# A change to a kernel

A Trainium2 kernel in raw Bass. Each change is traced through the code before it is run; then its result is given, and at the end why.

## The inputs

From the reference program:

~~~python
kernel_name = 'mk_gps_d2_gnn_r16_280b8b'
~~~

The reference program's inputs, by name, type and shape:

~~~text
x: float32 [3125, 256]
src: int32 [50000]
dst: int32 [50000]
edge_type_8: int32 [50000]
L0_gnn_W: float32 [8, 256, 256]
L0_gnn_attn_src: float32 [8, 32]
L0_gnn_attn_dst: float32 [8, 32]
L0_mix_W_qkv: float32 [256, 384]
L0_mix_W_out: float32 [128, 256]
L0_mix_b_out: float32 [256]
L0_ffn_Wr: float32 [256, 8]
L0_ffn_W1s: float32 [256, 1024]
L0_ffn_b1s: float32 [1024]
L0_ffn_W2s: float32 [1024, 256]
L0_ffn_b2s: float32 [256]
L0_ffn_W1p: float32 [8, 256, 1024]
L0_ffn_b1p: float32 [8, 1024]
L0_ffn_W2p: float32 [8, 1024, 256]
L0_ffn_b2p: float32 [8, 256]
L1_gnn_W1: float32 [256, 256]
L1_gnn_b1: float32 [256]
L1_gnn_W2: float32 [256, 256]
L1_gnn_att_src: float32 [256]
L1_gnn_att_dst: float32 [256]
L1_gnn_b2: float32 [256]
L1_mix_w_qkv: float32 [256, 768]
L1_mix_b_qkv: float32 [768]
L1_mix_norm_g: float32 [256]
L1_mix_norm_b: float32 [256]
L1_mix_w_fc1: float32 [256, 768]
L1_mix_b_fc1: float32 [768]
L1_mix_w_fc2: float32 [768, 256]
L1_mix_b_fc2: float32 [256]
L1_ffn_attention_mask: float32 [8, 1, 1, 256]
L1_ffn_wr: float32 [256, 1]
L1_ffn_br: float32 [1]
L1_ffn_w1: float32 [256, 1024]
L1_ffn_b1: float32 [1024]
L1_ffn_w2: float32 [1024, 256]
L1_ffn_b2: float32 [256]
~~~

## The kernel

This version passes the check below. Parts that the changes do not touch are left out, as marked.

~~~python
import itertools
from contextlib import ExitStack, contextmanager
import concourse.bass as bass
from concourse import mybir
ALU = mybir.AluOpType
ACT = mybir.ActivationFunctionType
AX = mybir.AxisListType
F32 = mybir.dt.float32
I32 = mybir.dt.int32
U32 = mybir.dt.uint32
P = 128
N = 3125
D = 256
DC = D // P
NT = (N + P - 1) // P
NP = NT * P
TAIL = N - (NT - 1) * P
U = 5
assert NT % U == 0
CREDIT = 5
# ... lines 21 to 24 left out
def before(u, slots, unroll=U):
    d = 1
    while ((u - d) % unroll) % slots != u % slots:
        d += 1
    return d
def earlier(i, u, slots, unroll=U):
    mine = [v for v in range(unroll) if v % slots == u % slots]
    return i * len(mine) + mine.index(u)
@contextmanager
def stage(nc, *names):
    here = next(STAGES)
    sems = [nc.alloc_semaphore(f"{n}_{here}") for n in names]
    with nc.Block() as block:
        yield (block, *sems)
    nc.clear_and_free_semaphores(sems)
    nc.all_engine_barrier()
class Mem:
    def __init__(self, nc):
        self.nc, self.ctx = nc, ExitStack()
    def __enter__(self):
        return self
    def __exit__(self, *a):
        return self.ctx.__exit__(*a)
    def sb(self, name, shape, dt=F32):
        return self.ctx.enter_context(self.nc.sbuf_tensor(name, shape, dt))
    def ps(self, name, shape, dt=F32):
        return self.ctx.enter_context(self.nc.psum_tensor(name, shape, dt))
def constants(nc, c, x, x_in):
    with Mem(nc) as m, stage(nc, "x_zeroed", "x_loaded", "iotas", "chain") as (block, x_zeroed, x_loaded, iotas, chain):
        part = c.part
        @block.gpsimd
        def _(pool):
            pool.iota(c.iota[:], [[1, P]], 0, 0, allow_small_or_imprecise_dtypes=True)
            pool.iota(part[:], [[0, 1]], 0, 1, allow_small_or_imprecise_dtypes=True)
            pool.iota(c.head[:], [[P, DC], [-D0, H0]], 0, 1, allow_small_or_imprecise_dtypes=True)
            pool.iota(c.token[:], [[P, NT]], 0, 1, allow_small_or_imprecise_dtypes=True).then_inc(iotas, 1)
        @block.sync
        def _(sp):
            full = (NT - 1) * P
            sp.dma_start(x[:, 0:NT - 1, :], x_in[0:full].rearrange("(t p) d -> p t d", p=P)).then_inc(x_loaded, 16)
            sp.wait_ge(x_zeroed, 1)
            sp.dma_start(x[0:TAIL, NT - 1, :], x_in[full:N]).then_inc(x_loaded, 16)
            sp.wait_ge(x_loaded, 32)
# ... lines 68 to 81 left out
        self.part = m.sb("part", [P, 1])
        self.iota = m.sb("iota", [P, P])
# ... lines 84 to 86 left out
        self.token = m.sb("token", [P, NT])
        self.valid = m.sb("valid", [P, NT])
        self.mask = m.sb("mask", [P, NT])
        self.ones = m.sb("ones", [P, P])
        self.ident = m.sb("ident", [P, P])
def layer_norm(nc, tag, c, x, xnt, xn=None, gain=None, bias=None):
    with Mem(nc) as m, stage(nc, *(tag + n for n in (
# ... lines 94 to 99 left out
        turn = m.ps(tag + "turn", [P, U, 512])
# ... lines 101 to 178 left out
def weights0(nc, c, a, cat):
    with Mem(nc) as m, stage(nc, "w_loaded", "av_loaded", "kv_loaded", "blocked", "turned", "kept", "scored") as (
# ... lines 181 to 184 left out
        turn = m.ps("turn0", [P, 2, 512])
        score = m.ps("score0", [P, DC, R0, 2 * H0])
        @block.sync
        def _(sp):
            sp.dma_start(w[:], a["L0_gnn_W"].rearrange("r o f -> (r o) f").rearrange("(q p) f -> p q f", p=P)).then_inc(w_loaded, 16)
            for s, n in enumerate(("attn_src", "attn_dst")):
                sp.dma_start(av[:, s, :], a["L0_gnn_" + n].rearrange("h d -> (h d)").rearrange("(k p) -> p k", p=P),
                             allow_slow_non_contiguous=True).then_inc(av_loaded, 16)
            sp.dma_start(cat[:, :, CK:COLS0], a["L0_mix_W_qkv"].rearrange("(k p) j -> p k j", p=P)[:, :, P:3 * P]).then_inc(kv_loaded, 16)
            sp.wait_ge(kv_loaded, 16)
# ... lines 195 to 225 left out
        def _(act):
            for r in range(R0):
                act.wait_ge(turned, r + 1)
                act.copy(cat[:, :, r * D:(r + 1) * D], turn[:, r % 2, :].rearrange("p (k o) -> p k o", k=DC)).then_inc(kept, 1)
def project0(nc, c, xnt, cat, values, source_scores, target, keys, vals):
    nb = len(CHUNKS0)
    with Mem(nc) as m, stage(nc, "staged", "used", "multiplied", "by_act", "by_dve", "stored0", "stored1", "zeroed") as (
            block, staged, used, multiplied, by_act, by_dve, stored0, stored1, zeroed):
        stored = (stored0, stored1)
# ... lines 235 to 241 left out
        def _(pool):
            with pool.Fori(0, NT // U) as i:
                for u in range(U):
                    t = i * U + u
                    pool.wait_ge(used, t - before(u, 2) + 1 + CREDIT)
                    pool.tensor_copy(slot[:, u % 2], xnt[:, :, bass.ts(t, P)]).then_inc(staged, 1)
# ... lines 248 to 303 left out
def linear_attention0(nc, c, a, keys, vals, g):
    scale = 32 ** -0.5
    with Mem(nc) as m, stage(nc, "loaded", "dve_did", "pe_did", "act_did", "exped") as (
# ... lines 307 to 314 left out
        inv = m.sb("inv0", [P, P])
# ... lines 316 to 318 left out
        turn = m.ps("mt0", [P, 512])
        rows = m.ps("mr0", [P, 512])
# ... lines 321 to 325 left out
        def _(sp):
            sp.dma_start(wq[:], a["L0_mix_W_qkv"].rearrange("(k p) j -> p k j", p=P)[:, :, 0:P]).then_inc(loaded, 16)
            sp.dma_start(wo[:], a["L0_mix_W_out"]).then_inc(loaded, 16)
# ... lines 329 to 351 left out
        def _(act):
            act.wait_ge(pe_did, 3)
            act.copy(wqt[:], turn[:, P:P + DC * P].rearrange("p (k f) -> p k f", k=DC)).then_inc(act_did, 1)
            act.wait_ge(dve_did, 5)
            act.activation(keys[:], keys[:], ACT.Exp).then_inc(exped, 1)
# ... lines 357 to 383 left out
        def _(pool):
            with pool.Fori(0, NT // U) as i:
                for u in range(U):
                    t = i * U + u
                    pool.wait_ge(multiplied, t - before(u, 2) + 1 + CREDIT)
                    pool.tensor_copy(slot[:, u % 2], xnt[:, :, bass.ts(t, P)]).then_inc(staged, 1)
# ... lines 390 to 401 left out
        def _(dve):
            dve.sem_inc(added, CREDIT)
            with dve.Fori(0, NT // U) as i:
                for u in range(U):
                    t = i * U + u
                    dve.wait_ge(multiplied, t + 1 + CREDIT)
                    dve.tensor_tensor(x[:, t, :], x[:, t, :], acc[:, u % 2, 0:D], ALU.add).then_inc(added, 1)
E = 50000
BLK = 256
NB = (E + BLK - 1) // BLK
G = NB + NT - 1
K2 = BLK // P
HALF = G // 2
# ... lines 415 to 417 left out
BH = NB // 2
# ... lines 419 to 424 left out
        self.step = m.sb("e_step", [HALF, 2, BLK])
        self.back = m.sb("e_back", [HALF, 2, BLK])
        self.first = m.sb("e_first", [HALF, 2, BLK])
        self.last = m.sb("e_last", [HALF, 2, BLK])
# ... lines 429 to 432 left out
def find_groups(nc, c, a, e, packed, tiles):
    with Mem(nc) as m, stage(nc, "zeroed", "loaded", "iotas", "packed", "stored", "counted", "chain",
# ... lines 435 to 441 left out
        cnt = m.sb("g_cnt", [BH, NT + 1])
# ... lines 443 to 450 left out
        cum = m.sb("g_cum", [P, NT])
        base = m.sb("g_base", [P, NT])
        base2 = m.sb("g_base2", [P, NT])
        gid = m.sb("g_gid", [P, 2])
# ... lines 455 to 461 left out
        row = m.sb("g_row", [P, 2], I32)
        tilei = m.sb("g_tilei", [P, 2], I32)
        got = m.sb("g_got", [HALF, 2, BLK], I32)
# ... lines 465 to 474 left out
        runs = m.sb("g_runs", [HALF, 2])
        rep = m.sb("g_rep", [HALF, 2, 3, H0])
        rows = m.sb("g_rows", [H0, 3, G])
# ... lines 478 to 481 left out
        turn = m.ps("g_turn", [P, 4, 512])
        trow = m.ps("g_trow", [P, 3, 512])
        @block.sync
        def _(sp):
# ... lines 486 to 497 left out
            for h in range(2):
                sp.dma_start(tiles[0, h * HALF:(h + 1) * HALF].rearrange("(g a) -> g a", a=1), tilei[0:HALF, h:h + 1],
                             allow_slow_non_contiguous=True).then_inc(tiles_out, 16)
# ... lines 501 to 504 left out
        def _(pool):
            pool.iota(gid[:], [[HALF, 2]], 0, 1, allow_small_or_imprecise_dtypes=True)
            pool.iota(tid[:], [[1, NT]], 0, 0, allow_small_or_imprecise_dtypes=True).then_inc(iotas, 1)
            pool.wait_ge(stored, 32)
            pool.wait_ge(chain, 17)
            for h in range(2):
                pool.indirect_dma_start(got[:, h, :], None, packed, bass.IndirectOffsetOnAxis(row[0:HALF, h:h + 1], 0)).then_inc(fetched, 16)
# ... lines 512 to 537 left out
        def _(dve):
            done = [0]
            def link(ins):
                done[0] += 1
                ins.then_inc(chain, 1)
                dve.wait_ge(chain, done[0])
# ... lines 544 to 594 left out
            for h in range(2):
                ins = dve.tensor_scalar(loc[:, h], f[:, 1, h], tile128[0:HALF, h:h + 1], None, ALU.add)
# ... lines 597 to 630 left out
def edge_scores(nc, tag, c, e, index, table, heads, target, by_relation, scores):
    width = R0 * heads if by_relation else 2
    with Mem(nc) as m, stage(nc, "indexed", "hot", "turned", "hot_kept", "matched", "chosen", "reduced", "summed", "scored",
# ... lines 634 to 636 left out
        rows = m.sb(tag + "rows", [P, U, K2, heads])
        one = m.sb(tag + "one", [P, 2, K2, P])
# ... lines 639 to 641 left out
        tot = m.sb(tag + "tot", [P, K2, heads])
        rid = m.sb(tag + "rid", [P, R0, heads])
        turn = m.ps(tag + "turn", [P, 2, K2, 256])
# ... lines 645 to 727 left out
def segment_softmax(nc, tag, c, e, heads, channels, scores):
    step = 512 // BLK
    pairs = [(h, q) for h in range(2) for q in range(0, channels, step)]
    with Mem(nc) as m, stage(nc, "turned", "kept", "scanned", "ends", "ends_turned", "rows", "carried", "carry_turned",
# ... lines 732 to 742 left out
        turn = m.ps(tag + "turn", [P, 4, 512])
# ... lines 744 to 839 left out
def aggregate(nc, tag, c, e, index, table, heads, weights, extra, acc):
    wide = D + extra
    with Mem(nc) as m, stage(nc, "indexed", "hot", "weighted", "ones", "multiplied", "added", "zeroed", "begun",
# ... lines 843 to 845 left out
        rows = m.sb(tag + "rows", [P, U, K2, D])
        one = m.sb(tag + "one", [P, 2, K2, P])
        msg = m.sb(tag + "msg", [P, 2, K2, wide]) if weights is not None else None
        part = m.ps(tag + "part", [P, 2, 512])
# ... lines 850 to 859 left out
        def _(act):
            act.wait_ge(zeroed, 1)
            with act.Fori(0, G // U) as i:
                for u in range(U):
                    g = i * U + u
                    act.wait_ge(added, g - U + 1 + CREDIT)
                    act.copy(idx[:, u, :], index[:, :, bass.ts(g, 1)].squeeze(2)).then_inc(indexed, 1)
# ... lines 867 to 883 left out
        def _(dve):
            if weights is not None:
                dve.memset(msg[:], 1.0)
            dve.memset(acc[:], 0.0).then_inc(zeroed, 1)
            dve.wait_ge(zeroed, 1)
            dve.sem_inc(added, CREDIT)
            def prepare(i, u):
                g = i * U + u
                dve.wait_ge(multiplied, g - before(u, 2) + 1 + CREDIT)
# ... lines 893 to 909 left out
            with dve.Fori(0, G // U) as i:
                for u in range(U):
# ... lines 912 to 918 left out
                    dve.wait_ge(added, g + CREDIT)
                    dve.tensor_tensor(acc[:, tile, :], acc[:, tile, :], part[:, u % 2, 0:wide], ALU.add).then_inc(added, 1)
def finish_attention0(nc, acc, x, degree):
    with Mem(nc) as m, stage(nc, "chain") as (block, chain):
        den = m.sb("f0_den", [P, NT, H0])
        inv = m.sb("f0_inv", [P, NT, H0])
        @block.vector
        def _(dve):
# ... lines 927 to 929 left out
            dve.reciprocal(inv[:], den[:]).then_inc(chain, 1)
            dve.wait_ge(chain, 2)
            v = acc[:, 0:NT, 0:D].rearrange("p t (h d) -> p t h d", h=H0)
            dve.tensor_tensor(v, v, inv[:].unsqueeze(3).broadcast_to([P, NT, H0, D0]), ALU.mult).then_inc(chain, 1)
            dve.wait_ge(chain, 3)
            dve.tensor_tensor(x[:], x[:], acc[:, 0:NT, 0:D], ALU.add)
def project(nc, tag, c, xnt, w, width, out, bias=None, masked=0):
    with Mem(nc) as m, stage(nc, "staged", "multiplied", "kept", "biased") as (block, staged, multiplied, kept, biased):
# ... lines 938 to 940 left out
        def _(pool):
            with pool.Fori(0, NT // U) as i:
                for u in range(U):
                    t = i * U + u
                    pool.wait_ge(multiplied, t - before(u, 2) + 1 + CREDIT)
                    pool.tensor_copy(slot[:, u % 2], xnt[:, :, bass.ts(t, P)]).then_inc(staged, 1)
        @block.tensor
        def _(pe):
            pe.sem_inc(multiplied, CREDIT)
            with pe.Fori(0, NT // U) as i:
                for u in range(U):
                    t = i * U + u
                    pe.wait_ge(staged, t + 1)
                    pe.wait_ge(kept, t - before(u, 2) + 1 + CREDIT)
# ... lines 955 to 961 left out
        def _(dve):
            dve.sem_inc(kept, CREDIT)
            with dve.Fori(0, NT // U) as i:
                for u in range(U):
                    t = i * U + u
                    dve.wait_ge(multiplied, t + 1 + CREDIT)
                    if masked:
                        last = dve.tensor_scalar(out[:, t, 0:masked], acc[:, u % 2, 0:masked], c.valid[:, bass.ts(t, 1)], None, ALU.mult)
                    if masked < width:
                        last = dve.tensor_copy(out[:, t, masked:width], acc[:, u % 2, masked:width])
# ... lines 972 to 978 stand in the diff
        inv = m.sb("r_inv", [P, NT])
        rw = m.sb("r_rw", [P, NT, NX])
# ... lines 981 to 988 stand in the diff
        @block.scalar
        def _(act):
            act.wait_ge(chain, 2)
            act.activation(logits[:], logits[:], ACT.Exp).then_inc(exped, 1)
        @block.vector
        def _(dve):
            done = [0]
            def link(ins):
                done[0] += 1
                ins.then_inc(chain, 1)
                dve.wait_ge(chain, done[0])
# ... lines 1000 to 1003 left out
            link(dve.reciprocal(inv[:], total[:]))
            link(dve.tensor_tensor(rw[:], logits[:], wide(inv[:]), ALU.mult))
            for n in range(2):
                link(dve.tensor_reduce(best[:, n], rw[:], AX.X, ALU.max))
                link(dve.tensor_tensor(same[:], rw[:], wide(best[:, n]), ALU.is_equal))
                link(dve.scalar_tensor_tensor(out=place[:], in0=same[:], scalar=-TOP_BIG, in1=numbers, op0=ALU.mult, op1=ALU.add))
                link(dve.tensor_reduce(first[:], place[:], AX.X, ALU.min))
                link(dve.tensor_scalar(first[:], first[:], TOP_BIG, None, ALU.add))
                link(dve.tensor_tensor(one[:, n], wide(first[:]), numbers, ALU.is_equal))
                if n == 0:
# ... lines 1014 to 1110 stand in the diff
        def _(sp):
            for dst, src in pairs:
                sp.dma_start(dst, src, allow_slow_non_contiguous=True).then_inc(loaded, 16)
            sp.wait_ge(loaded, 16 * len(pairs))
def row_of(v):
    return v.rearrange("(a d) -> a d", a=1)
def columns_of(v):
    return v.rearrange("(k p) -> p k", p=P)
def turn_tokens(nc, tag, c, x, xt):
    with Mem(nc) as m, stage(nc, "staged", "turned", "kept") as (block, staged, turned, kept):
        slot = m.sb(tag + "slot", [P, 2, D])
        turn = m.ps(tag + "turn", [P, 2, 512])
        @block.vector
        def _(dve):
            with dve.Fori(0, NT // U) as i:
                for u in range(U):
                    t = i * U + u
                    dve.wait_ge(turned, t - before(u, 2) + 1 + CREDIT)
                    dve.tensor_copy(slot[:, u % 2, :], x[:, t, :]).then_inc(staged, 1)
        @block.tensor
        def _(pe):
            pe.sem_inc(turned, CREDIT)
            with pe.Fori(0, NT // U) as i:
                for u in range(U):
                    t = i * U + u
                    pe.wait_ge(staged, t + 1)
                    pe.wait_ge(kept, t - before(u, 2) + 1 + CREDIT)
                    for k in range(DC):
                        last = pe.transpose(turn[:, u % 2, k * P:(k + 1) * P], slot[:, u % 2, k * P:(k + 1) * P], c.ident[:])
                    last.then_inc(turned, 1)
        @block.scalar
        def _(act):
            act.sem_inc(kept, CREDIT)
            with act.Fori(0, NT // U) as i:
                for u in range(U):
                    t = i * U + u
                    act.wait_ge(turned, t + 1 + CREDIT)
                    act.copy(xt[:, :, bass.ts(t, P)], turn[:, u % 2, 0:D].rearrange("p (k t) -> p k t", k=DC)).then_inc(kept, 1)
def source_table1(nc, h, degree, dinv, table):
    with Mem(nc) as m, stage(nc, "chain", "rooted", "stored") as (block, chain, rooted, stored):
        deg, root, r0, r1, r2, r3 = (m.sb("d_" + n, [P, NT]) for n in ("deg", "root", "r0", "r1", "r2", "r3"))
        @block.scalar
        def _(act):
            act.wait_ge(chain, 1)
            act.activation(root[:], deg[:], ACT.Sqrt).then_inc(rooted, 1)
        @block.vector
        def _(dve):
# ... lines 1158 to 1169 left out
            dve.tensor_tensor(h[:], h[:], dinv[:].unsqueeze(2).broadcast_to([P, NT, D]), ALU.mult).then_inc(chain, 1)
        @block.sync
        def _(sp):
            sp.wait_ge(chain, 7)
            sp.dma_start(table.rearrange("(t p) d -> p t d", p=P), h[:]).then_inc(stored, 16)
            sp.wait_ge(stored, 16)
def finish_gcn(nc, acc, h, dinv, bias):
    with stage(nc, "chain") as (block, chain):
        @block.vector
        def _(dve):
            dve.tensor_tensor(h[:], h[:], acc[:, 0:NT, :], ALU.add).then_inc(chain, 1)
            dve.wait_ge(chain, 1)
            dve.tensor_tensor(h[:], h[:], dinv[:].unsqueeze(2).broadcast_to([P, NT, D]), ALU.mult).then_inc(chain, 1)
            dve.wait_ge(chain, 2)
            dve.tensor_tensor(h[:], h[:], bias[:].unsqueeze(1).broadcast_to([P, NT, D]), ALU.add).then_inc(chain, 1)
            dve.wait_ge(chain, 3)
            dve.tensor_scalar(h[:], h[:], 0.0, None, ALU.max)
def tables2(nc, h, att, tmp, target, source_scores, table):
    with Mem(nc) as m, stage(nc, "chain", "stored") as (block, chain, stored):
# ... lines 1189 to 1191 left out
        def _(dve):
            dve.memset(target[:, NT, :], 0.0)
            for s in range(2):
                if s:
                    dve.wait_ge(chain, 2)
                dve.tensor_tensor(tmp[:, 0:NT, 0:D], h[:], att[:, s, :].unsqueeze(1).broadcast_to([P, NT, D]), ALU.mult).then_inc(chain, 1)
                dve.wait_ge(chain, 2 * s + 1)
                dve.tensor_reduce(sc[:, s, :], tmp[:, 0:NT, 0:D], AX.X, ALU.add).then_inc(chain, 1)
# ... lines 1200 to 1205 left out
        def _(sp):
            sp.dma_start(table.rearrange("(t p) d -> p t d", p=P), h[:]).then_inc(stored, 16)
            sp.wait_ge(chain, 4)
            sp.dma_start(source_scores.rearrange("(t p) a -> p (t a)", p=P), sc[:, 0, :], allow_slow_non_contiguous=True).then_inc(stored, 16)
            sp.wait_ge(stored, 32)
def finish_gat(nc, acc, h, degree, bias, x):
    with Mem(nc) as m, stage(nc, "chain") as (block, chain):
        some, n, inv_n, own, own2, own3, own4, den, den2, inv = (
            m.sb("fg_" + k, [P, NT]) for k in ("some", "n", "inv_n", "own", "own2", "own3", "own4", "den", "den2", "inv"))
        @block.vector
        def _(dve):
            done = [0]
            def link(ins):
                done[0] += 1
                ins.then_inc(chain, 1)
                dve.wait_ge(chain, done[0])
            def wide(v):
                return v[:].unsqueeze(2).broadcast_to([P, NT, D])
# ... lines 1224 to 1238 left out
def channel_attention1(nc, c, kv, wq, bq, g, bias):
    with Mem(nc) as m, stage(nc, "dve_did", "pe_did", "exped") as (block, dve_did, pe_did, exped):
# ... lines 1241 to 1249 left out
        inv = m.sb("c_inv", [P, DC])
        attt = m.sb("c_attt", [P, DC, P])
        acc = m.ps("c_acc", [P, DC, 512])
        turn = m.ps("c_turn", [P, 512])
# ... lines 1254 to 1279 left out
        def _(act):
            act.wait_ge(dve_did, 4)
            act.activation(att[:], att[:], ACT.Exp).then_inc(exped, 1)
# ... lines 1283 to 1313 left out
def select_top(nc, c, w, weights_row, gate):
    with Mem(nc) as m, stage(nc, "chain", "stored", "loaded", "counted", "turned") as (
            block, chain, stored, loaded, counted, turned):
        wide = m.sb("k_wide", [P, NP])
        above = m.sb("k_above", [P, NP])
        clean, cnt, low, cand, ind, scan, excl, pos, pos2, early, less, tie, sel = (
            m.sb("k_" + n, [P, NT]) for n in ("clean", "cnt", "low", "cand", "ind", "scan", "excl", "pos", "pos2", "early", "less", "tie", "sel"))
        best = m.sb("k_best", [P, 1])
# ... lines 1322 to 1324 left out
        tri = m.sb("k_tri", [P, P])
# ... lines 1326 to 1329 left out
        def _(sp):
            sp.wait_ge(chain, 2)
            sp.dma_start(weights_row.rearrange("a (t p) -> p (a t)", p=P), clean[:], allow_slow_non_contiguous=True).then_inc(stored, 16)
            sp.wait_ge(stored, 16)
            sp.dma_start(wide[:], weights_row.broadcast_to([P, NP])).then_inc(loaded, 16)
        @block.tensor
        def _(pe):
            pe.wait_ge(chain, 5)
            pe.transpose(tp[0:1, 0:P], best[:], c.ident[:]).then_inc(turned, 1)
            pe.wait_ge(chain, 6)
            pe.matmul(bp[:, 0:1], c.ones[0:1, :], edge1[:], start=True, stop=True).then_inc(turned, 1)
            pe.wait_ge(chain, 10)
            pe.matmul(pp[:, 0, 0:NT], tri[:], ind[:], start=True, stop=True)
            pe.matmul(pp[:, 1, 0:NT], c.ones[:], ind[:], start=True, stop=True).then_inc(turned, 1)
        @block.vector
        def _(dve):
            done = [0]
            def link(ins):
                done[0] += 1
                ins.then_inc(chain, 1)
                dve.wait_ge(chain, done[0])
            link(dve.tensor_tensor(low[:], w, c.valid[:], ALU.mult))
            link(dve.tensor_tensor(clean[:], low[:], c.mask[:], ALU.add))
            dve.wait_ge(loaded, 16)
            with dve.Fori(0, NT // U) as i:
                for u in range(U):
                    t = i * U + u
                    dve.wait_ge(counted, t + 1)
                    dve.tensor_scalar(above[:], wide[:], clean[:, bass.ts(t, 1)], 0.0, ALU.is_gt, ALU.add,
                                      accum_out=cnt[:, bass.ts(t, 1)]).then_inc(counted, 1)
# ... lines 1360 to 1363 left out
            dve.wait_ge(turned, 1)
            link(dve.tensor_reduce(edge1[:], tp[0:1, 0:P], AX.X, ALU.max))
            dve.wait_ge(turned, 2)
# ... lines 1367 to 1370 left out
            dve.wait_ge(turned, 3)
# ... lines 1372 to 1380 left out
        def _(act):
            act.sem_inc(counted, 1)
# ... lines 1383 to 1385 left out
        def _(dve):
            dve.tensor_tensor(x[:], x[:], y[:], ALU.add)
def store(nc, x, out):
    with stage(nc, "stored") as (block, stored):
        @block.sync
        def _(sp):
            full = (NT - 1) * P
            sp.dma_start(out[0:full].rearrange("(t p) d -> p t d", p=P), x[:, 0:NT - 1, :]).then_inc(stored, 16)
            sp.dma_start(out[full:N], x[0:TAIL, NT - 1, :]).then_inc(stored, 16)
            sp.wait_ge(stored, 32)
def debug(nc, name, ap, shape):
    with stage(nc, name + "_d") as (block, s):
        t = nc.dram_tensor(name, shape, F32).ap()
        @block.sync
        def _(sp):
            sp.dma_start(t, ap).then_inc(s, 16)
            sp.wait_ge(s, 16)
# ... lines 1403 to 1408 stand in the diff
    weights_row = nc.dram_tensor("weights_row", [1, NP], F32).ap()
    values = nc.dram_tensor("values0", [R0 * NP, D], F32).ap()
    source_scores = nc.dram_tensor("source_scores0", [R0 * NP, H0], F32).ap()
    with Mem(nc) as m:
        c = Consts(m)
        x = m.sb("x", [P, NT, D])
        xnt = m.sb("xnt", [P, DC, NP])
# ... lines 1416 to 1421 stand in the diff
            debug(nc, "dbg_first", e.first[:], [HALF, 2, BLK])
            debug(nc, "dbg_last", e.last[:], [HALF, 2, BLK])
            debug(nc, "dbg_cont", e.cont[:], [H0, G + 1])
            debug(nc, "dbg_through", e.through[:], [H0, G + 2])
            return
        layer_norm(nc, "ln0_", c, x, xnt)
        with Mem(nc) as m0:
            target = m0.sb("target0", [P, NT + 1, R0 * H0])
            with Mem(nc) as m1:
                cat = m1.sb("cat0", [P, DC, COLS0])
                keys = m1.sb("keys0", [P, NT, P])
# ... lines 1433 to 1440 left out
            with Mem(nc) as m1:
                scores = m1.sb("scores0", [P, K2, G, H0])
                acc = m1.sb("acc_0", [P, NT + 1, D + H0 + 1])
                edge_scores(nc, "es0_", c, e, e.value_row, source_scores, H0, target, True, scores)
                if DEBUG == 3:
                    debug(nc, "dbg_s", scores[:], [P, K2, G, H0])
                segment_softmax(nc, "sm0_", c, e, H0, H0, scores)
                if DEBUG == 3:
                    debug(nc, "dbg_w", scores[:], [P, K2, G, H0])
                aggregate(nc, "ag0_", c, e, e.value_row, values, H0, scores, H0 + 1, acc)
                finish_attention0(nc, acc, x, degree)
                if DEBUG == 3:
# ... lines 1453 to 1470 stand in the diff
        with Mem(nc) as m0:
            h = m0.sb("h1", [P, NT, D])
            dinv = m0.sb("dinv", [P, NT])
            with Mem(nc) as m1:
                xn = m1.sb("xn1", [P, NT, D])
                layer_norm(nc, "ln2_", c, x, xnt, xn)
                with Mem(nc) as m2:
                    w1 = m2.sb("gw1", [P, DC, D])
                    load(nc, (w1[:], a["L1_gnn_W1"].rearrange("(k p) d -> p k d", p=P)))
                    project(nc, "p1_", c, xnt, w1, D, h)
# ... lines 1481 to 1510 left out
            with Mem(nc) as m1:
                w2 = m1.sb("gw2", [P, DC, D])
# ... lines 1513 to 1528 left out
                    debug(nc, "dbg_x2", x[:], [P, NT, D])
        with Mem(nc) as m0:
            xn = m0.sb("xn2", [P, NT, D])
            wr = m0.sb("wr2", [P, DC, 1])
            br = m0.sb("br2", [1, 1])
            w = m0.sb("w2", [P, NT, 1])
            gate = m0.sb("gate2", [P, NT, 1])
            load(nc, (wr[:], a["L1_ffn_wr"].rearrange("(k p) e -> p k e", p=P)), (br[:], row_of(a["L1_ffn_br"])))
            layer_norm(nc, "ln4_", c, x, xnt, xn)
            project(nc, "pw_", c, xnt, wr, 1, w, br)
            select_top(nc, c, w[:, :, 0], weights_row, gate)
# ... lines 1540 to 1546 stand in the diff
    "L0_mix_" + n for n in ("W_qkv", "W_out", "b_out")] + [
    "L0_ffn_" + n for n in ("Wr", "W1s", "b1s", "W2s", "b2s", "W1p", "b1p", "W2p", "b2p")] + [
    "L1_gnn_" + n for n in ("W1", "b1", "W2", "att_src", "att_dst", "b2")] + [
    "L1_mix_" + n for n in ("w_qkv", "b_qkv", "norm_g", "norm_b", "w_fc1", "b_fc1", "w_fc2", "b_fc2")] + [
    "L1_ffn_" + n for n in ("wr", "br", "w1", "b1", "w2", "b2")]
def kernel(**inputs):
    import numpy as _np
    import concourse.bacc as _bacc
    from concourse import mybir as _mybir
    from concourse.bass_utils import run_bass_kernel_spmd as _run
    nc = _bacc.Bacc("TRN2", target_bir_lowering=False, num_devices=1)
# ... lines 1558 to 1566 left out
~~~

## The check

Each version is built for the chip and then run in the instruction-level simulator with its race detector on. The run must end, and the outputs must be finite and agree with the reference within bounds. A version can fail by a data race, a semaphore race, a deadlock, NaN or inf, wrong values, a read of memory that it has not written, or a refusal by the build. The simulator fills memory that was never written with NaN and refuses most reads of bytes that still belong to an earlier tile. The race detector takes semaphore waits and drains, with what follows from them, as order. Queue order serves between TensorE's matmuls and transposes, except in the row-tile case below; on another engine it does not order a compute instruction's write after an earlier compute instruction's read, whatever the distance. It also counts as data races, when nothing orders them, two engines on one PSUM bank and 32-partition quadrant, reads included; two matmuls from different row tiles of one tiling mode into one bank and quadrant; and two Pool instructions in which different Q7 cores both read or both write the same 16 partitions, the cores being counted from each operand's start partition. A wait on an engine's compute instruction covers its earlier compute instructions. Most reads of SBUF or PSUM bytes last written under another tensor's name are refused, padding included.

## Change 1, to the kernel above

~~~diff
--- before.py
+++ after.py
@@ -972,7 +972,7 @@
                     last.then_inc(kept, 1)
 NX = 8
 TOP_BIG = 1.0e6
-def route(nc, c, logits, gate):
+def route(nc, c, logits, one, best):
     with Mem(nc) as m, stage(nc, "chain", "exped") as (block, chain, exped):
         top = m.sb("r_top", [P, NT])
         total = m.sb("r_total", [P, NT])
@@ -981,8 +981,6 @@
         same = m.sb("r_same", [P, NT, NX])
         place = m.sb("r_place", [P, NT, NX])
         first = m.sb("r_first", [P, NT])
-        one = m.sb("r_one", [P, 2, NT, NX])
-        best = m.sb("r_best", [P, 2, NT])
         def wide(v):
             return v.unsqueeze(2).broadcast_to([P, NT, NX])
         numbers = c.iota[:, 0:NX].unsqueeze(1).broadcast_to([P, NT, NX])
@@ -1014,97 +1012,260 @@
                     link(dve.scalar_tensor_tensor(out=rw[:], in0=one[:, 0], scalar=-4.0, in1=rw[:], op0=ALU.mult, op1=ALU.add))
             link(dve.tensor_tensor(total[:], best[:, 0], best[:, 1], ALU.add))
             link(dve.reciprocal(inv[:], total[:]))
-            link(dve.tensor_tensor(best[:], best[:], inv[:].unsqueeze(1).broadcast_to([P, 2, NT]), ALU.mult))
+            dve.tensor_tensor(best[:], best[:], inv[:].unsqueeze(1).broadcast_to([P, 2, NT]), ALU.mult)
+GM = 256
+NG = 2 * N // GM + NX
+NSLOT = NG * GM
+assert NG % 2 == 0
+def place_tokens(nc, c, one, slots, expert):
+    with Mem(nc) as m, stage(nc, "chain", "summed") as (block, chain, summed):
+        tri = m.sb("pl_tri", [P, P])
+        cnt = m.sb("pl_cnt", [P, NT, NX])
+        keep = m.sb("pl_keep", [P, NX, NT])
+        tot = m.sb("pl_tot", [P, NX, NT])
+        cum = m.sb("pl_cum", [P, NX, NT])
+        ng1, ng2, cumg, base, gid = (m.sb("pl_" + n, [P, NG]) for n in ("ng1", "ng2", "cumg", "base", "gid"))
+        ngi = m.sb("pl_ngi", [P, NX], I32)
+        pos = m.sb("pl_pos", [P, NX, NT])
+        mine = m.sb("pl_mine", [P, 2, NT, NX])
+        row = m.sb("pl_row", [P, 2, NT])
+        spare = m.sb("pl_spare", [P, 2, NT])
+        less = m.sb("pl_less", [P, NG, NX])
+        ps = m.ps("pl_ps", [P, 2, 512])
+        @block.tensor
+        def _(pe):
+            pe.wait_ge(chain, 3)
+            flat = cnt[:].rearrange("p t e -> p (t e)")
+            pe.matmul(ps[:, 0, 0:NT * NX], tri[:], flat, start=True, stop=True)
+            pe.matmul(ps[:, 1, 0:NT * NX], c.ones[:], flat, start=True, stop=True).then_inc(summed, 1)
+        @block.vector
+        def _(dve):
+            done = [0]
+            def link(ins):
+                done[0] += 1
+                ins.then_inc(chain, 1)
+                dve.wait_ge(chain, done[0])
+            link(dve.tensor_scalar(tri[:], c.iota[:], c.part[:, 0:1], None, ALU.is_gt))
+            link(dve.tensor_tensor(cnt[:], one[:, 0], one[:, 1], ALU.add))
+            link(dve.tensor_tensor(cnt[:], cnt[:], c.valid[:].unsqueeze(2).broadcast_to([P, NT, NX]), ALU.mult))
+            link(dve.memset(keep[:], 1.0))
+            link(dve.memset(keep[:, :, 0:1], 0.0))
+            dve.wait_ge(summed, 1)
+            link(dve.tensor_copy(tot[:], ps[:, 1, 0:NT * NX].rearrange("p (t e) -> p e t", e=NX)))
+            link(dve.tensor_tensor_scan(cum[:].rearrange("p e t -> p (e t)"), keep[:].rearrange("p e t -> p (e t)"),
+                                        tot[:].rearrange("p e t -> p (e t)"), 0.0, ALU.mult, ALU.add))
+            link(dve.tensor_scalar(ng1[:, 0:NX], cum[:, :, NT - 1], float(GM - 1), None, ALU.add))
+            link(dve.tensor_copy(ngi[:], ng1[:, 0:NX]))
+            link(dve.tensor_scalar(ngi[:], ngi[:], GM.bit_length() - 1, None, ALU.arith_shift_right))
+            link(dve.tensor_copy(ng2[:, 0:NX], ngi[:]))
+            link(dve.tensor_tensor_scan(cumg[:, 0:NX], c.ones[:, 0:NX], ng2[:, 0:NX], 0.0, ALU.mult, ALU.add))
+            link(dve.tensor_tensor(base[:, 0:NX], cumg[:, 0:NX], ng2[:, 0:NX], ALU.subtract))
+            link(dve.tensor_scalar(base[:, 0:NX], base[:, 0:NX], float(GM), None, ALU.mult))
+            link(dve.tensor_tensor(pos[:], cum[:], tot[:], ALU.subtract))
+            link(dve.tensor_tensor(pos[:], pos[:], base[:, 0:NX].unsqueeze(2).broadcast_to([P, NX, NT]), ALU.add))
+            link(dve.tensor_tensor(pos[:], pos[:], ps[:, 0, 0:NT * NX].rearrange("p (t e) -> p e t", e=NX), ALU.add))
             for n in range(2):
-                link(dve.tensor_tensor(one[:, n], one[:, n], wide(best[:, n]), ALU.mult))
-            dve.tensor_tensor(gate[:], one[:, 0], one[:, 1], ALU.add)
-def mlp(nc, tag, c, xnt, x, act_func, hidden, solo, many=None, gate=None):
+                link(dve.tensor_tensor(mine[:, n], one[:, n], pos[:].rearrange("p e t -> p t e"), ALU.mult))
+            link(dve.tensor_reduce(row[:], mine[:], AX.X, ALU.add))
+            for n in range(2):
+                link(dve.tensor_scalar(spare[:, n], c.token[:], float(NSLOT - N + n * P), None, ALU.add))
+                link(dve.tensor_tensor(row[:, n], row[:, n], spare[:, n], ALU.subtract))
+                link(dve.tensor_tensor(row[:, n], row[:, n], c.valid[:], ALU.mult))
+                link(dve.tensor_tensor(row[:, n], row[:, n], spare[:, n], ALU.add))
+            link(dve.tensor_copy(slots[:], row[:]))
+            link(dve.tensor_tensor(less[:], cumg[:, 0:NX].unsqueeze(1).broadcast_to([P, NG, NX]),
+                                   c.iota[:, 0:NG].unsqueeze(2).broadcast_to([P, NG, NX]), ALU.is_le))
+            link(dve.tensor_reduce(gid[:], less[:], AX.X, ALU.add))
+            dve.tensor_scalar(expert[:], gid[:], float(NX - 1), None, ALU.min)
+def zero_rows(nc, rows):
+    with Mem(nc) as m, stage(nc, "zeroed", "stored") as (block, zeroed, stored):
+        z = m.sb("z_z", [P, 8, D])
+        @block.vector
+        def _(dve):
+            dve.memset(z[:], 0.0).then_inc(zeroed, 1)
+        @block.sync
+        def _(sp):
+            sp.wait_ge(zeroed, 1)
+            for q in range(NSLOT // (8 * P)):
+                sp.dma_start(rows[q * 8 * P:(q + 1) * 8 * P].rearrange("(k p) d -> p k d", p=P), z[:]).then_inc(stored, 16)
+            sp.wait_ge(stored, 16 * (NSLOT // (8 * P)))
+def scatter_tokens(pool, xn, slots, rows, scattered):
+    for n in range(2):
+        for t in range(NT):
+            pool.indirect_dma_start(rows, bass.IndirectOffsetOnAxis(slots[:, n, t:t + 1], 0), xn[:, t, :], None).then_inc(scattered, 16)
+    pool.wait_ge(scattered, 16 * 2 * NT)
+def run_experts(nc, c, rows, out_rows, expert, w1p, b1p, w2p, b2p, hidden):
+    fb = hidden // P
+    gt = GM // P
+    with Mem(nc) as m, stage(nc, "loaded0", "loaded1", "turned", "kept", "up", "shaped", "down", "out0", "out1",
+                             "stored0", "stored1") as (
+            block, loaded0, loaded1, turned, kept, up, shaped, down, out0, out1, stored0, stored1):
+        loaded, out_made, stored = (loaded0, loaded1), (out0, out1), (stored0, stored1)
+        w1 = m.sb("x_w1", [P, 2, DC, hidden])
+        w2 = m.sb("x_w2", [P, 2, fb, D])
+        b1 = m.sb("x_b1", [P, 2, fb])
+        b2 = m.sb("x_b2", [P, 2, D])
+        xr = m.sb("x_xr", [P, 2, gt, D])
+        xt = m.sb("x_xt", [P, DC, GM])
+        hid = m.sb("x_hid", [P, fb, GM])
+        y = m.sb("x_y", [P, 2, gt, D])
+        turn = m.ps("x_turn", [P, DC, GM])
+        up_ps = m.ps("x_up", [P, 3, 512])
+        down_ps = m.ps("x_down", [P, gt, 512])
+        @block.sync
+        def _(sp):
+            def load(b, g):
+                e = sp.value_load(expert[0:1, bass.ds(g, 1)], min_val=0, max_val=NX - 1)
+                sp.dma_start(xr[:, b], rows[bass.ds(g * GM, GM)].rearrange("(k p) d -> p k d", p=P)).then_inc(loaded[b], 16)
+                sp.dma_start(w1[:, b], w1p[e].rearrange("(k p) f -> p k f", p=P)).then_inc(loaded[b], 16)
+                sp.dma_start(b1[:, b], b1p[e].rearrange("(k p) -> p k", p=P), allow_slow_non_contiguous=True).then_inc(loaded[b], 16)
+                sp.dma_start(w2[:, b], w2p[e].rearrange("(k p) f -> p k f", p=P)).then_inc(loaded[b], 16)
+                sp.dma_start(b2[:, b], b2p[e].rearrange("(a d) -> a d", a=1).broadcast_to([P, D])).then_inc(loaded[b], 16)
+            def save(b, g, i):
+                sp.wait_ge(out_made[b], i + 1 + b)
+                sp.dma_start(out_rows[bass.ds(g * GM, GM)].rearrange("(k p) d -> p k d", p=P), y[:, b]).then_inc(stored[b], 16)
+            for b in range(2):
+                sp.sem_inc(stored[b], 16)
+                load(b, b)
+            with sp.Fori(0, NG // 2 - 1) as i:
+                for b in range(2):
+                    save(b, i * 2 + b, i)
+                    load(b, i * 2 + 2 + b)
+            for b in range(2):
+                save(b, NG - 2 + b, NG // 2 - 1)
+            for b in range(2):
+                sp.wait_ge(stored[b], 16 * (NG // 2 + 1))
+        @block.tensor
+        def _(pe):
+            with pe.Fori(0, NG // 2) as i:
+                for b in range(2):
+                    g = i * 2 + b
+                    pe.wait_ge(loaded[b], (i + 1) * 80)
+                    pe.wait_ge(kept, g + 1)
+                    for k in range(DC):
+                        for j in range(gt):
+                            last = pe.transpose(turn[:, k, j * P:(j + 1) * P], xr[:, b, j, k * P:(k + 1) * P], c.ident[:])
+                    last.then_inc(turned, 1)
+                    pe.wait_ge(kept, g + 2)
+                    for f in range(fb):
+                        pe.wait_ge(shaped, g * fb + f + 1 - before(f, 3, fb) + CREDIT)
+                        for k in range(DC):
+                            last = pe.matmul(up_ps[:, f % 3, 0:GM], w1[:, b, k, f * P:(f + 1) * P], xt[:, k, :], start=(k == 0), stop=(k == DC - 1))
+                        last.then_inc(up, 1)
+                    pe.wait_ge(shaped, (g + 1) * fb + CREDIT)
+                    for j in range(gt):
+                        pe.wait_ge(out_made[1 - b], i + 1)
+                        for f in range(fb):
+                            last = pe.matmul(down_ps[:, j, 0:D], hid[:, f, j * P:(j + 1) * P], w2[:, b, f, :], start=(f == 0), stop=(f == fb - 1))
+                        last.then_inc(down, 1)
+        @block.scalar
+        def _(act):
+            act.sem_inc(kept, 1)
+            act.sem_inc(shaped, CREDIT)
+            with act.Fori(0, NG // 2) as i:
+                for b in range(2):
+                    g = i * 2 + b
+                    act.wait_ge(turned, g + 1)
+                    act.copy(xt[:], turn[:]).then_inc(kept, 1)
+                    for f in range(fb):
+                        act.wait_ge(up, g * fb + f + 1)
+                        act.activation(hid[:, f, :], up_ps[:, f % 3, 0:GM], ACT.Gelu, bias=b1[:, b, f:f + 1]).then_inc(shaped, 1)
+        @block.vector
+        def _(dve):
+            dve.sem_inc(out_made[1], 1)
+            with dve.Fori(0, NG // 2) as i:
+                for b in range(2):
+                    g = i * 2 + b
+                    dve.wait_ge(stored[b], (i + 1) * 16)
+                    for j in range(gt):
+                        dve.wait_ge(down, g * gt + j + 1)
+                        last = dve.tensor_tensor(y[:, b, j, :], down_ps[:, j, 0:D], b2[:, b, :], ALU.add)
+                    last.then_inc(out_made[b], 1)
+def gather_experts(nc, x, slots, best, out_rows):
+    depth = 4
+    with Mem(nc) as m, stage(nc, "added", *(f"got{s}" for s in range(depth))) as (block, added, *got):
+        y = m.sb("y_y", [P, depth, 2, D])
+        @block.gpsimd
+        def _(pool):
+            for t in range(NT):
+                if t >= depth:
+                    pool.wait_ge(added, 2 * (t - depth + 1))
+                for n in range(2):
+                    pool.indirect_dma_start(y[:, t % depth, n, :], None, out_rows,
+                                            bass.IndirectOffsetOnAxis(slots[:, n, t:t + 1], 0)).then_inc(got[t % depth], 16)
+        @block.vector
+        def _(dve):
+            for t in range(NT):
+                dve.wait_ge(got[t % depth], 32 * (t // depth + 1))
+                for n in range(2):
+                    if n:
+                        dve.wait_ge(added, 2 * t + 1)
+                    dve.scalar_tensor_tensor(out=x[:, t, :], in0=y[:, t % depth, n, :], scalar=best[:, n, t:t + 1],
+                                             in1=x[:, t, :], op0=ALU.mult, op1=ALU.add).then_inc(added, 1)
+def mlp(nc, tag, c, xnt, x, act_func, hidden, weights, gate=None, scatter=None):
     fb = hidden // P
     chunk = U * P
     half = chunk // 2
-    n_many = 0 if many is None else many[0].shape[0]
-    with Mem(nc) as m, stage(nc, "loaded0", "loaded1", "freed0", "freed1", "up", "shaped", "down", "added", "biased") as (
-            block, loaded0, loaded1, freed0, freed1, up, shaped, down, added, biased):
-        loaded, freed = (loaded0, loaded1), (freed0, freed1)
-        nbuf = 2 if n_many else 1
-        w1 = m.sb(tag + "w1", [P, nbuf, DC, hidden])
-        w2 = m.sb(tag + "w2", [P, nbuf, fb, D])
-        b1 = m.sb(tag + "b1", [P, nbuf, fb])
-        b2 = m.sb(tag + "b2", [P, nbuf, D])
+    with Mem(nc) as m, stage(nc, "loaded", "up", "shaped", "down", "added", "biased", "scattered") as (
+            block, loaded, up, shaped, down, added, biased, scattered):
+        w1 = m.sb(tag + "w1", [P, DC, hidden])
+        w2 = m.sb(tag + "w2", [P, fb, D])
+        b1 = m.sb(tag + "b1", [P, fb])
+        b2 = m.sb(tag + "b2", [P, D])
         hid = m.sb(tag + "hid", [P, fb, chunk])
         up_ps = m.ps(tag + "up", [P, 2, 2, 512])
         down_ps = m.ps(tag + "down", [P, 2, 512])
-        def experts(eng, step):
-            step(0, 0, 0, None)
-            if n_many:
-                with eng.Fori(0, n_many // 2) as i:
-                    step(1, i, i * 2 + 1, i * 2)
-                    step(0, i + 1, i * 2 + 2, i * 2 + 1)
+        @block.gpsimd
+        def _(pool):
+            if scatter is not None:
+                scatter_tokens(pool, *scatter, scattered)
         @block.sync
         def _(sp):
-            sp.sem_inc(freed0, 1)
-            sp.sem_inc(freed1, 1)
-            def load(b, used, seq, e):
-                sp.wait_ge(freed[b], used + 1)
-                a1, c1, a2, c2 = solo if e is None else (w[e] for w in many)
-                sp.dma_start(w1[:, b], a1.rearrange("(k p) f -> p k f", p=P)).then_inc(loaded[b], 16)
-                sp.dma_start(b1[:, b], c1.rearrange("(k p) -> p k", p=P), allow_slow_non_contiguous=True).then_inc(loaded[b], 16)
-                sp.dma_start(w2[:, b], a2.rearrange("(k p) f -> p k f", p=P)).then_inc(loaded[b], 16)
-                sp.dma_start(b2[:, b], c2.rearrange("(a d) -> a d", a=1).broadcast_to([P, D])).then_inc(loaded[b], 16)
-            experts(sp, load)
+            a1, c1, a2, c2 = weights
+            sp.dma_start(w1[:], a1.rearrange("(k p) f -> p k f", p=P)).then_inc(loaded, 16)
+            sp.dma_start(b1[:], columns_of(c1), allow_slow_non_contiguous=True).then_inc(loaded, 16)
+            sp.dma_start(w2[:], a2.rearrange("(k p) f -> p k f", p=P)).then_inc(loaded, 16)
+            sp.dma_start(b2[:], row_of(c2).broadcast_to([P, D])).then_inc(loaded, 16)
         @block.tensor
         def _(pe):
-            def run(b, used, seq, e):
-                with pe.Fori(0, NT // U) as j:
-                    q = seq * (NT // U) + j
-                    pe.wait_ge(loaded[b], (used + 1) * 64)
+            pe.wait_ge(loaded, 64)
+            with pe.Fori(0, NT // U) as j:
+                for f in range(fb):
+                    pe.wait_ge(shaped, j * fb + f - 2 + 1 + CREDIT)
+                    for n in range(2):
+                        for k in range(DC):
+                            last = pe.matmul(up_ps[:, f % 2, n, 0:half], w1[:, k, f * P:(f + 1) * P],
+                                             xnt[:, k, bass.ds(j * chunk + n * half, half)], start=(k == 0), stop=(k == DC - 1))
+                    last.then_inc(up, 1)
+                pe.wait_ge(shaped, (j + 1) * fb + CREDIT)
+                for u in range(U):
+                    pe.wait_ge(added, j * U + u - before(u, 2) + 1 + CREDIT)
                     for f in range(fb):
-                        pe.wait_ge(shaped, q * fb + f - 2 + 1 + CREDIT)
-                        for n in range(2):
-                            for k in range(DC):
-                                last = pe.matmul(up_ps[:, f % 2, n, 0:half], w1[:, b, k, f * P:(f + 1) * P],
-                                                 xnt[:, k, bass.ds(j * chunk + n * half, half)], start=(k == 0), stop=(k == DC - 1))
-                        last.then_inc(up, 1)
-                    pe.wait_ge(shaped, (q + 1) * fb + CREDIT)
-                    for u in range(U):
-                        pe.wait_ge(added, q * U + u - before(u, 2) + 1 + CREDIT)
-                        for f in range(fb):
-                            last = pe.matmul(down_ps[:, u % 2, 0:D], hid[:, f, u * P:(u + 1) * P], w2[:, b, f, :],
-                                             start=(f == 0), stop=(f == fb - 1))
-                        last.then_inc(down, 1)
-            experts(pe, run)
+                        last = pe.matmul(down_ps[:, u % 2, 0:D], hid[:, f, u * P:(u + 1) * P], w2[:, f, :],
+                                         start=(f == 0), stop=(f == fb - 1))
+                    last.then_inc(down, 1)
         @block.scalar
         def _(act):
             act.sem_inc(shaped, CREDIT)
-            def run(b, used, seq, e):
-                with act.Fori(0, NT // U) as j:
-                    q = seq * (NT // U) + j
-                    for f in range(fb):
-                        act.wait_ge(up, q * fb + f + 1)
-                        act.activation(hid[:, f, :].rearrange("p (n t) -> p n t", n=2), up_ps[:, f % 2, :, 0:half],
-                                       act_func, bias=b1[:, b, f:f + 1]).then_inc(shaped, 1)
-            experts(act, run)
+            with act.Fori(0, NT // U) as j:
+                for f in range(fb):
+                    act.wait_ge(up, j * fb + f + 1)
+                    act.activation(hid[:, f, :].rearrange("p (n t) -> p n t", n=2), up_ps[:, f % 2, :, 0:half],
+                                   act_func, bias=b1[:, f:f + 1]).then_inc(shaped, 1)
         @block.vector
         def _(dve):
             dve.sem_inc(added, CREDIT)
-            def run(b, used, seq, e):
-                with dve.Fori(0, NT // U) as j:
-                    dve.wait_ge(loaded[b], (used + 1) * 64)
-                    for u in range(U):
-                        t = j * U + u
-                        n = seq * NT + t
-                        weight = 1.0 if gate is None or (many is not None and e is None) else (
-                            gate[:, t, 0:1] if e is None else gate[:, t, bass.ds(e, 1)])
-                        dve.wait_ge(down, n + 1)
-                        dve.scalar_tensor_tensor(out=x[:, t, :], in0=down_ps[:, u % 2, 0:D], scalar=weight,
-                                                 in1=x[:, t, :], op0=ALU.mult, op1=ALU.add).then_inc(added, 1)
-                        dve.wait_ge(added, n + 1 + CREDIT)
-                        last = dve.scalar_tensor_tensor(out=x[:, t, :], in0=b2[:, b, :], scalar=weight,
-                                                        in1=x[:, t, :], op0=ALU.mult, op1=ALU.add)
-                        last.then_inc(biased, 1)
-                dve.wait_ge(biased, (seq + 1) * NT)
-                dve.sem_inc(freed[b], 1)
-            experts(dve, run)
+            dve.wait_ge(loaded, 64)
+            with dve.Fori(0, NT // U) as j:
+                for u in range(U):
+                    t = j * U + u
+                    weight = 1.0 if gate is None else gate[:, t, 0:1]
+                    dve.scalar_tensor_tensor(out=x[:, t, :], in0=b2[:], scalar=weight,
+                                             in1=x[:, t, :], op0=ALU.mult, op1=ALU.add).then_inc(biased, 1)
+                    dve.wait_ge(biased, t + 1)
+                    dve.wait_ge(down, t + 1)
+                    dve.scalar_tensor_tensor(out=x[:, t, :], in0=down_ps[:, u % 2, 0:D], scalar=weight,
+                                             in1=x[:, t, :], op0=ALU.mult, op1=ALU.add).then_inc(added, 1)
 def load(nc, *pairs):
     with stage(nc, "loaded") as (block, loaded):
         @block.sync
@@ -1403,6 +1564,8 @@
 def program(nc, a, out):
     packed = nc.dram_tensor("packed", [NB, BLK], I32).ap()
     tiles = nc.dram_tensor("tiles", [1, G], I32).ap()
+    expert_in = nc.dram_tensor("expert_in", [NSLOT + 2 * P, D], F32).ap()
+    expert_out = nc.dram_tensor("expert_out", [NSLOT + 2 * P, D], F32).ap()
     rows1 = nc.dram_tensor("rows1", [NP, D], F32).ap()
     rows2 = nc.dram_tensor("rows2", [NP, D], F32).ap()
     source_scores2 = nc.dram_tensor("source_scores2", [NP, 1], F32).ap()
@@ -1416,6 +1579,7 @@
         e = Edges(m)
         degree = m.sb("degree", [P, NT])
         constants(nc, c, x, a["x"])
+        zero_rows(nc, expert_in)
         find_groups(nc, c, a, e, packed, tiles)
         if DEBUG == 2:
             debug(nc, "dbg_local", e.local[:], [P, 2, K2, HALF])
@@ -1453,18 +1617,24 @@
                     debug(nc, "dbg_x", x[:], [P, NT, D])
                     debug(nc, "dbg_deg", degree[:], [P, NT])
                     return
-        layer_norm(nc, "ln1_", c, x, xnt)
         with Mem(nc) as m0:
             wr = m0.sb("wr0", [P, DC, NX])
             logits = m0.sb("logits", [P, NT, NX])
-            gate = m0.sb("gate", [P, NT, NX])
+            one = m0.sb("one", [P, 2, NT, NX])
+            best = m0.sb("best", [P, 2, NT])
+            slots = m0.sb("slots", [P, 2, NT], I32)
+            expert = m0.sb("expert", [P, NG], I32)
             load(nc, (wr[:], a["L0_ffn_Wr"].rearrange("(k p) e -> p k e", p=P)))
-            project(nc, "rt_", c, xnt, wr, NX, logits)
-            route(nc, c, logits, gate)
-            if DEBUG == 4:
-                debug(nc, "dbg_gate", gate[:], [P, NT, NX])
-            mlp(nc, "ff0_", c, xnt, x, ACT.Gelu, 1024, tuple(a["L0_ffn_" + n] for n in ("W1s", "b1s", "W2s", "b2s")),
-                tuple(a["L0_ffn_" + n] for n in ("W1p", "b1p", "W2p", "b2p")), gate)
+            with Mem(nc) as m1:
+                xn = m1.sb("xn0", [P, NT, D])
+                layer_norm(nc, "ln1_", c, x, xnt, xn)
+                project(nc, "rt_", c, xnt, wr, NX, logits)
+                route(nc, c, logits, one, best)
+                place_tokens(nc, c, one, slots, expert)
+                mlp(nc, "ff0_", c, xnt, x, ACT.Gelu, 1024, tuple(a["L0_ffn_" + n] for n in ("W1s", "b1s", "W2s", "b2s")),
+                    scatter=(xn, slots, expert_in))
+            run_experts(nc, c, expert_in, expert_out, expert, *(a["L0_ffn_" + n] for n in ("W1p", "b1p", "W2p", "b2p")), 1024)
+            gather_experts(nc, x, slots, best, expert_out)
             if DEBUG == 4:
                 debug(nc, "dbg_x", x[:], [P, NT, D])
                 return
@@ -1540,7 +1710,7 @@
             if DEBUG == 5:
                 debug(nc, "dbg_g", gate[:], [P, NT, 1])
             add(nc, x, xn)
-            mlp(nc, "ff2_", c, xnt, x, ACT.Gelu_apprx_tanh, 1024, tuple(a["L1_ffn_" + n] for n in ("w1", "b1", "w2", "b2")), None, gate)
+            mlp(nc, "ff2_", c, xnt, x, ACT.Gelu_apprx_tanh, 1024, tuple(a["L1_ffn_" + n] for n in ("w1", "b1", "w2", "b2")), gate)
         store(nc, x, out)
 DEBUG = 0
 INPUTS = ["x", "src", "dst", "edge_type_8"] + ["L0_gnn_" + n for n in ("W", "attn_src", "attn_dst")] + [
~~~

### Trace

1. The hunks, in the diff's order.
   - `route` takes `one` and `best` from the caller. The gate products go, and the last `best` op loses its link.
   - `place_tokens` is new: `tri`, `cnt`, scans, PSUM `ps` (2 banks), outputs `slots` and `expert`.
   - `zero_rows` fills DRAM `rows`, and `scatter_tokens` issues 50 indirect DMAs.
   - `run_experts` is new: doubled weights, 6 PSUM banks, 11 semaphores.
   - `gather_experts` is new: a 4-deep `y` and `got0..3`.
   - `mlp` is cut to one weight set, with bias before product and an optional scatter.
   - `program` adds DRAM `expert_in` and `expert_out` of `[NSLOT + 2 * P, D]`, and rewires the `mlp` calls of `ff0_` and `ff2_`.

2. Constants: NT = 25, NP = 3200, TAIL = 53. NG = 6250 // 256 + 8 = 24 + 8 = 32, and NSLOT = 8192. The groups needed are at most floor((6250 + 8·255) / 256) = 32, so NG suffices. `NG % 2 == 0` holds.

3. `route`: does anything after the unlinked `best` op depend on it inside the stage? It is the last instruction there, and `stage` ends with a barrier. `one` is no longer multiplied in place, so it stays 0/1.

4. `place_tokens`: PE waits `chain` 3, which is `tri`, the sum, then the masked `cnt`. `tri[p, j] = j > p`, so `tri.T @ cnt` counts partitions below m. The output is 200 fp32 columns, inside one bank. DVE reads `ps` only after `summed` 1, carried by the second matmul and covering the first. The scan with `keep` zero at t = 0 restarts per expert, and `cum - tot` is the exclusive prefix. The shift is by `256.bit_length() - 1` = 8 on int32. Each DVE op is linked, and no op has two PSUM inputs. `gid` counts `cumg <= g`, capped at 7.

5. Slots of padding tokens: the name `valid` is taken as zero there, its fill being left out. `spare` = token + 8192 - 3125 + 128n. For t = 24, p = 53..127, tokens are 3125..3199, so `spare` is 8192..8266 for n = 0 and 8320..8394 for n = 1. `(row - spare) * valid + spare` leaves those values. They are below 8448, so in bounds, and unique within a DMA, as the Trainium skill's DMA page asks of a scatter.

6. `zero_rows` writes 8 × 1024 = 8192 rows of `expert_in`. Groups read rows 0..8191, every one zeroed or scattered. The scatter is in a later stage, and its `wait_ge(scattered, 800)` ends it before `run_experts`.

7. `run_experts`, loads: each `load` adds 5 × 16 = 80, and PE waits `(i + 1) * 80`, the full count. At i = 0 the SP's `save(1, 1, 0)` waits `out_made[1]` 2, that is, the initial 1 plus one result. The reload of b thus follows DVE's use of b. DVE waited for `down`, which followed all PE reads and, through `shaped`, ACT's read of `b1`. The last saves use i = 15 and wait 16 and 17, which the totals meet.

8. `run_experts`, PSUM. Turn: group g waits `kept` g + 1, the value after g copies with the initial 1. Up: `before(0, 3, 8)` is 2, so f = 0 of group g waits 8g + 4, which is the activation of f = 6 in group g - 1 (5 + 8g - 1). For f = 2 it is 5, naming f = 5. Down: b = 0 at i = 0 waits `out_made[1]` 1, the credit. At i = 7 it waits 8, one credit plus seven groups of b = 1. For b = 1 it waits `out_made[0]` i + 1. Both banks are then drained. Could ACT overwrite `hid` or `xt` early? Its `turned` and `up` waits follow PE's earlier matmuls, and the TensorE page of the Trainium skill has matmuls start and complete in program order.

9. `y` and `stored`: DVE waits `stored[b]` (i + 1)·16, the credit first and then each save. Only one save per b is in flight, so a partial count cannot stand in for another DMA.

10. `mlp`: DVE adds the bias, waits `biased` t + 1, waits `down` t + 1, then adds the product. The two writes of `x[:, t]` are ordered. PE's reuse of `down_ps` still follows `added`, which starts at CREDIT: for u = 0, `before` is 1? With U = 5, u = 4 has the same parity as 0, so d = 1, and the wait names the product just before. With one load, 64 covers all four DMAs, and ACT's `b1` is covered through `up`.

11. `gather_experts`, order: slot t % 4 is reused after `added` 2(t - 3), both uses of tile t - 4. At t = 24 the wait is 42 and `got0` must reach 32·7 = 224, seven uses (t = 0, 4, .., 24). Reads and writes are ordered.

12. `gather_experts`, contents: who writes the rows that tile 24 gathers? The index is `slots[:, n, 24:25]` over all 128 partitions. By step 5, partitions 53..127 name rows 8192..8266 and 8320..8394 of `expert_out`. The only writer of `expert_out` is `save`, `out_rows[bass.ds(g * GM, GM)]` with g = 0..31, ending at row 8191. `zero_rows` is called on `expert_in` alone. Nothing writes rows 8192..8447 of `expert_out`, so these 150 gathered rows are fill, NaN in the simulator.

13. Is the NaN stopped? The op is `y * best + x` into `x[:, t, :]` on all partitions with no `valid` factor, so `x[53:128, 24, :]` becomes NaN. `store` skips those rows, but `layer_norm(nc, "ln2_", c, x, xnt, xn)` takes all of `x`. Later `link(dve.tensor_tensor(low[:], w, c.valid[:], ALU.mult))` multiplies by zero, which keeps a NaN. The same holds for `masked` in `project`. The masks do not clean it.

14. Forecast: orders, banks and counts close. The certain fault on any schedule is the gather of unwritten tail rows of `expert_out`. The rows are in bounds DRAM filled with NaN, so the NaN entering `x` is the likely first report. A refusal of the read itself is the second possibility.

Verdict before the run: it produces NaN or inf (chance of passing: 8 in 100).

### Result

The version produced NaN or inf.

~~~text
NonfiniteError: expert_out has 19200 nan elements, 58.59375% of the runs that the gather moves
~~~

## Trying a fix

Step 12 names the fault. At tile 24 the 75 partitions from `TAIL` on gather rows of `expert_out` past `NSLOT`: 75 × 256 = 19200 elements, and 75 / 128 = 58.59375% of one gather. `zero_rows` must also fill those 2 * P spare rows.

~~~diff
--- before.py
+++ after.py
@@ -1078,5 +1078,5 @@
             link(dve.tensor_reduce(gid[:], less[:], AX.X, ALU.add))
             dve.tensor_scalar(expert[:], gid[:], float(NX - 1), None, ALU.min)
-def zero_rows(nc, rows):
+def zero_rows(nc, rows, spare):
     with Mem(nc) as m, stage(nc, "zeroed", "stored") as (block, zeroed, stored):
         z = m.sb("z_z", [P, 8, D])
@@ -1089,5 +1089,6 @@
             for q in range(NSLOT // (8 * P)):
                 sp.dma_start(rows[q * 8 * P:(q + 1) * 8 * P].rearrange("(k p) d -> p k d", p=P), z[:]).then_inc(stored, 16)
-            sp.wait_ge(stored, 16 * (NSLOT // (8 * P)))
+            sp.dma_start(spare.rearrange("(k p) d -> p k d", p=P), z[:, 0:2]).then_inc(stored, 16)
+            sp.wait_ge(stored, 16 * (NSLOT // (8 * P) + 1))
 def scatter_tokens(pool, xn, slots, rows, scattered):
     for n in range(2):
@@ -1580,5 +1581,5 @@
         degree = m.sb("degree", [P, NT])
         constants(nc, c, x, a["x"])
-        zero_rows(nc, expert_in)
+        zero_rows(nc, expert_in, expert_out[NSLOT:NSLOT + 2 * P])
         find_groups(nc, c, a, e, packed, tiles)
         if DEBUG == 2:
~~~

The ninth DMA fills rows 8192 to 8447 of `expert_out`, and `save` never touches them. The final wait becomes 16 × 9 = 144, the full count, so the zeros land before any later stage. Padding tokens then add `best` times zero, which is finite as long as `best` is finite there. No memory is added. The remaining risk is a wrong value or order in `gather_experts` or later that the NaN hid, which weighs little. Chance of passing: 89 in 100.

The patched version passed the check.

The run confirms that `zero_rows` with the spare rows of `expert_out` passes; the patched version was not run on a chip. The patch cures the fault: the gathered rows are now written, and the full wait of 144 puts the zeros before later stages. It gives up no part of the change, at the cost of one more DMA. Limiting tile 24 to `TAIL` partitions in `gather_experts`, in both the gathers and the add, would be another place.

## Why change 1 failed

The deciding rule comes from the check: memory that was never written holds NaN. A gather reads each row that its index names, padding tokens included, so each such row needs a writer. Before the change `mlp` added the expert results to `x` straight from `down_ps` and `b2`, with no gather from DRAM.

On a chip the gather would add whatever those rows held to padding rows of `x`. `clean` is built by multiplying by `c.valid`, which removes finite leftovers but not NaN, so chip harm is unclear (not run).

The trace in hindsight. The forecast was right, by the real cause. Step 12 decided it, with the padding slots from step 5. Step 14 is false in "the NaN entering `x` is the likely first report": the message names `expert_out`, at the gather, before the add. Step 13's claim "The masks do not clean it" rested partly on left-out lines of `layer_norm` and `project`, and no run tests it: the failing run stopped earlier, and the patched version has no such NaN. Step 4's "Each DVE op is linked" is not true of the last one: `dve.tensor_scalar(expert[:], gid[:], float(NX - 1), None, ALU.min)` carries no `link`, which does no harm because nothing follows it in a stage that ends with a barrier. The recounts of semaphores, banks and slots in steps 7 to 11 agree with the code, and the patched version, which keeps those lines, passed.

To carry over. When a change sends padding tokens to spare rows past the real ones in a DRAM scatter and gather pair, check that the spare rows of the gathered tensor are written too, not only those of the scattered one, or that the gather leaves them out.
